# A change to a kernel

A Trainium2 kernel in raw Bass. Each change is traced through the code before it is run; then its result is given, and at the end why.

## The inputs

From the reference program:

~~~python
kernel_name = 'mk_xattn_seq_d1_seqx_r4_2e50fa'
_drawn_inputs = setup_inputs
def setup_inputs(seed: int=0):
    np.random.seed(seed)
    _w = jnp.asarray
    def _rec_inputs():
        import jax
        import jax.numpy as jnp
        _rk = jax.random.key(seed)
        x = -0.000125 + 0.9999 * jax.random.normal(jax.random.fold_in(_rk, 1), (8, 512, 512), jnp.float32)
        _lenS = 512 - jax.random.randint(jax.random.fold_in(_rk, 7), (8,), 0, max(1, 512 // 4) + 1, jnp.int32)
        _lenS2 = 1601 - jax.random.randint(jax.random.fold_in(_rk, 8), (8,), 0, max(1, 1601 // 4) + 1, jnp.int32)
        _ctx_1024P = jax.random.normal(jax.random.fold_in(_rk, 11), (8, 16, 256), jnp.float32)
        _ctx_1024c = jax.random.dirichlet(jax.random.fold_in(_rk, 511), 0.3 * jnp.ones((16,), jnp.float32), (8, 1601))
        _ctx_1024t = jnp.einsum('bsk,bkd->bsd', _ctx_1024c, _ctx_1024P)
        _ctx_1024t = _ctx_1024t * jax.lax.rsqrt(jnp.mean(jnp.square(_ctx_1024t)) + 1e-12) * 0.953939
        ctx_1024 = 4.13588e-05 + 0.999923 * (_ctx_1024t + 0.3 * jax.random.normal(jax.random.fold_in(_rk, 611), (8, 1601, 256), jnp.float32))
        return (x, ctx_1024)
    x, ctx_1024 = _rec_inputs()
    def _L0_xattn_setup():
        import jax, jax.numpy as jnp
        import numpy as np
        EPS = 1e-06
        def _rmsnorm(x, w):
            var = jnp.mean(jnp.square(x), axis=-1, keepdims=True)
            return x * jax.lax.rsqrt(var + EPS) * w
        key = jax.random.key(seed)
        ks = jax.random.split(key, 6)
        B, N, M = (4, 1024, 512)
        d_model, memory_dim = (512, 256)
        hidden_states = jax.random.normal(ks[0], (B, N, d_model), dtype=jnp.float32)
        memory = jax.random.normal(ks[1], (B, M, memory_dim), dtype=jnp.float32)
        W_mem = jax.random.normal(ks[2], (d_model, memory_dim), dtype=jnp.float32) / np.sqrt(memory_dim)
        W_gate = jax.random.normal(ks[3], (d_model, 2 * d_model), dtype=jnp.float32) / np.sqrt(2 * d_model)
        b_gate = jax.random.normal(ks[4], (d_model,), dtype=jnp.float32) * 0.01
        norm_w = jnp.ones((d_model,), dtype=jnp.float32)
        return {'hidden_states': hidden_states, 'memory': memory, 'W_mem': W_mem, 'W_gate': W_gate, 'b_gate': b_gate, 'norm_w': norm_w}
    _L0_xattn_all = _L0_xattn_setup()
    _L0_xattn_in = {k: v for k, v in _L0_xattn_all.items() if k in ('W_mem', 'W_gate', 'b_gate', 'norm_w')}
    del _L0_xattn_all
    return {'x': x, 'ctx_1024': ctx_1024, 'L0_xattn_W_mem': _L0_xattn_in['W_mem'], 'L0_xattn_W_gate': _L0_xattn_in['W_gate'], 'L0_xattn_b_gate': _L0_xattn_in['b_gate'], 'L0_xattn_norm_w': _L0_xattn_in['norm_w']}
def setup_inputs(seed=0):
    import zlib
    import numpy as np
    out = dict(_drawn_inputs(seed))
    spreads = {'L0_xattn_norm_w': (1.0, 0.2)}
    factors = {'L0_xattn_b_gate': 51.813}
    for name, (base, spread) in spreads.items():
        noise = np.random.default_rng([zlib.crc32(name.encode()), seed]).standard_normal(out[name].shape)
        drawn = base * np.exp(spread * noise) if base else spread * noise
        out[name] = jnp.asarray(drawn.astype(out[name].dtype))
    for name, factor in factors.items():
        out[name] = (out[name] * factor).astype(out[name].dtype)
    return out
~~~

## The kernel

This version passes the check below. Parts that the changes do not touch are left out, as marked.

~~~python
import math
from contextlib import ExitStack
import concourse.bass as bass
from concourse import mybir
ALU = mybir.AluOpType
ACT = mybir.ActivationFunctionType
AX = mybir.AxisListType
F32 = mybir.dt.float32
F32R = mybir.dt.float32r
P = 128
BLOCK = 32
BLOCKS = P // BLOCK
EPS = 1e-6
def xattn_kernel(nc: bass.Bass, x, mem, w, wg, b_gate, norm_w, out):
    B, N, D = x.shape
    _, M, C = mem.shape
    NT = N // P
    DT = D // P
    CT = C // P
    MT = -(-M // P)
    LAST = M - (MT - 1) * P
    MP = -(-MT // 2)
    TMP_RING = 4
    LO_RING = 10
    RAW_PAIRS = 4
    ROW_BLOCKS = -(-M // BLOCK)
    BEHIND = P - LAST
    REST = LAST - BEHIND
    assert N == 512 and D == 512 and C == 256 and MT % 2 == 1 and M % BLOCK == 1
    def rows(t):
        return P if t < MT - 1 else LAST
    with ExitStack() as ctx:
        def sb(name, shape, dt=F32):
            return ctx.enter_context(nc.sbuf_tensor(name, shape, dt))
        def sem(name):
            return ctx.enter_context(nc.semaphore(name))
# ... lines 37 to 41 left out
        mem_raw = sb("mem_raw", [P, 2 * RAW_PAIRS, C])
# ... lines 43 to 56 left out
        gate = sb("gate", [P, NT, D])
        x_again = sb("x_again", [P, 2, D])
        w_hi = sb("w_hi", [P, DT, C], F32R)
        w_lo = sb("w_lo", [P, DT, C], F32R)
# ... lines 61 to 66 left out
        bias_rows = sb("bias_rows", [P, D])
        norm_rows = sb("norm_rows", [P, D])
        run = sb("run", [P, N])
        psum_rows = sb("psum_rows", [P, N])
        ident = sb("ident", [P, P])
        fused = sb("fused", [P, NT, D + 1])
        squares_out = sb("squares_out", [P, D + 1])
        col_max = sb("col_max", [P, N // BLOCK])
        pair_max = sb("pair_max", [P // 2, N // BLOCK])
        row_max = sb("row_max", [P, N // BLOCK])
        r_sum = sb("r_sum", [P, NT])
        sum_parts = sb("sum_parts", [P, N // BLOCK])
        sum_pairs = sb("sum_pairs", [P // 2, N // BLOCK])
        p_total = sb("p_total", [P, NT])
        r_half = sb("r_half", [P, NT])
        sq_sum = sb("sq_sum", [P, NT])
        r_rms = sb("r_rms", [P, NT])
        minus_half = sb("minus_half", [P, NT])
        wg2t_hi, wg2t_lo = p_lo[:, 2 : 2 + DT, :], p_lo[:, 2 + DT : 2 + 2 * DT, :]
        w_raw = x_again[:, :, :].rearrange("p a (k c) -> p (a k) c", c=C)
        wg_raw = [(gate, fused)[i // 2][:, 2 * (i % 2) : 2 * (i % 2) + 2, 0:D] for i in range(DT)]
        bank = [ctx.enter_context(nc.psum_tensor(f"bank{i}", [P, 512], F32)) for i in range(8)]
        U_BANK, S_BANK, MAX_BANK, G_BANK, CTX_BANK = 0, 2, 3, 4, 6
        QX_BANKS = (2, 4)
        GX_BANKS = (0, 1, 2, 4)
        TAIL_G_BANKS, TAIL_CTX_BANKS = (4, 5, 2, 3), (6, 7, 0, 1)
        def gx_bank(j, first):
            return bank[QX_BANKS[j % 2] if first else GX_BANKS[j]]
        def g_bank(j, tail):
            return bank[TAIL_G_BANKS[j] if tail else G_BANK + j % 2]
        def ctx_bank(j, tail):
            return bank[TAIL_CTX_BANKS[j] if tail else CTX_BANK + j % 2]
        def x_bank(k, first):
            return bank[(6, 7, 3, 0)[k] if first else CTX_BANK + k % 2]
        def tile_columns(ap, k, tiles):
            if len(ap.shape) == 2:
                return ap.rearrange("p (t f) -> p t f", t=tiles)[:, k, :]
            return ap.rearrange("p a (t f) -> p a t f", t=tiles)[:, :, k, :]
        SUM_BANK = 7
        def s_bank(t):
            return bank[S_BANK + t % 3]
        def mt_bank(p):
            return bank[5 + p % 2]
        in_x, in_w, in_wg, in_rows = sem("in_x"), sem("in_w"), sem("in_wg"), sem("in_rows")
        in_x_first = [sem(f"in_x_first{k}") for k in range(NT)]
        in_mem = [sem(f"in_mem{p}") for p in range(MP)]
        stacked = sem("stacked")
        in_blocks = [sem(f"in_blocks{g}") for g in range(2)]
        in_x_again = [sem(f"in_x_again{i}") for i in range(2)]
        fused_free = [sem(f"fused_free{j}") for j in range(NT)]
        cleared, ready_ident, ready_pad = sem("cleared"), sem("ready_ident"), sem("ready_pad")
        w_split_hi, w_split_lo = sem("w_split_hi"), sem("w_split_lo")
        pe_wt, wt_split_hi, wt_split_lo = sem("pe_wt"), sem("wt_split_hi"), sem("wt_split_lo")
        pe_mt, pe_s = sem("pe_mt"), sem("pe_s")
        max_blocks, max_paired, max_joined = sem("max_blocks"), sem("max_paired"), sem("max_joined")
        max_doubled, max_copied, max_spread = sem("max_doubled"), sem("max_copied"), sem("max_spread")
        pe_ctx, pe_g, pe_gx = sem("pe_ctx"), sem("pe_g"), sem("pe_gx")
        pe_xt, pe_q, pe_u = sem("pe_xt"), sem("pe_q"), sem("pe_u")
        pe_u_first = sem("pe_u_first")
        s_copied, mt_has_hi, mem_has_hi = sem("s_copied"), sem("mt_has_hi"), sem("mem_has_hi")
        exp_done, p_has_hi, xt_has_hi = sem("exp_done"), sem("p_has_hi"), sem("xt_has_hi")
        q_has_hi, u_has_hi = sem("q_has_hi"), sem("u_has_hi")
        tanh_done, squares_done = sem("tanh_done"), sem("squares_done")
        xt_done, mt_done = sem("xt_done"), sem("mt_done")
        run_done, mt_has_lo, mem_has_lo = sem("run_done"), sem("mt_has_lo"), sem("mem_has_lo")
        col_max_done, shifted = sem("col_max_done"), sem("shifted")
        p_has_lo, xt_has_lo, q_has_lo = sem("p_has_lo"), sem("xt_has_lo"), sem("q_has_lo")
        u_has_lo, gx_done, r_first, r_done = sem("u_has_lo"), sem("gx_done"), sem("r_first"), sem("r_done")
        z_done, gated, fused_done = sem("z_done"), sem("gated"), sem("fused_done")
        root_done, out_done = sem("root_done"), sem("out_done")
        ready_half = sem("ready_half")
        scaled = sem("scaled")
        sum_blocks, sum_reduced, sum_paired, summed = (
            sem("sum_blocks"), sem("sum_reduced"), sem("sum_paired"), sem("summed"))
        normed, normed_last, tail_done = sem("normed"), sem("normed_last"), sem("tail_done")
        p_added = sem("p_added")
        WT, WG2T, WG1T, V = range(0, 2), range(2, 6), range(6, 10), range(10, 12)
        FUSED_FREED_AT = [(V[0], 0), (V[0], 1), (V[0], 2), (V[1], 0)]
        WG2T_AT = [7, 8, 9, 10]
        X_AT = [6, 7, 9, 10]
        X_BLOCKS_AT = [4, 5, 7, 8]
        MEM_BLOCKS_AT = [10, 11]
        QUERY_AT = 9
        WARM_BEFORE_X = [12, 4, 0, 0]
        ADD_AT = [11, 12]
        SPLIT_BY_SCORES = {0: [0], 2: [1], 4: [2], 5: [3], 6: [4, 5]}
        SPLIT_BY_SOFTMAX = {5: [6]}
        LATE_SPLITS = {6: [4], 10: [5, 6]}
        BIAS_AT = [3, 4, 10, 10]
        ON_POOL = 2
        def mem_in_bank(engine, b, p):
            if isinstance(b, int) and b == 0 and p < 2:
                engine.wait_ge(pe_mt, p + 1)
            else:
                engine.wait_ge(mt_done, MP * b + p - 1)
        def mem_pair(p):
            n, slot = min(2, MT - 2 * p), 2 * (p % RAW_PAIRS)
            return slice(2 * p, 2 * p + n), slice(slot, slot + n), (P if n == 2 else LAST)
        def weight_bank(g):
            return bank[(1, 7, 0, 1, 7, 0, 4, 5, 6, 7, 0, 1)[g]]
        block = ctx.enter_context(nc.Block())
        @block.sync
        def _(sp):
            def load_x(b):
                for k in range(DT):
                    for a in range(BLOCKS):
                        d = k * P + a * BLOCK
                        src = x[b, :, d : d + BLOCK].rearrange("(r j) i -> j r i", j=BLOCK)
                        sp.dma_start(x_blocks[a * BLOCK : (a + 1) * BLOCK, k, :, :], src).then_inc(in_x, 16)
            def load_mem_blocks(b, g):
                r0, r1 = ((0, 4 * P // BLOCK), (4 * P // BLOCK, ROW_BLOCKS - 1))[g]
                for c in range(CT):
                    for a in range(BLOCKS):
                        f = c * P + a * BLOCK
                        src = mem[b, r0 * BLOCK : r1 * BLOCK, f : f + BLOCK].rearrange("(r j) i -> j r i", j=BLOCK)
                        sp.dma_start(mem_blocks[a * BLOCK : (a + 1) * BLOCK, c, r0:r1, :], src).then_inc(in_blocks[g], 16)
                if g == 1:
                    sp.dma_start(mem_blocks[0:P:BLOCK, :, r1, :],
                                 mem[b, M - 1, :].rearrange("(c a i) -> a c i", c=CT, i=BLOCK)).then_inc(in_blocks[g], 16)
            def load_mem(b, p):
                slot = 2 * (p % RAW_PAIRS)
                if p < MP - 1:
                    src = mem[b, 2 * p * P : (2 * p + 2) * P, :].rearrange("(t p) c -> p t c", p=P)
                    sp.dma_start(mem_raw[:, slot : slot + 2, :], src).then_inc(in_mem[p], 16)
                else:
                    sp.dma_start(mem_raw[0:LAST, slot, :], mem[b, (MT - 1) * P : M, :]).then_inc(in_mem[p], 16)
                    sp.dma_start(mem_raw[LAST:P, slot, :], mem[b, (MT - 1) * P : (MT - 1) * P + BEHIND, :]
                                 ).then_inc(in_mem[p], 16)
            def stack_last_tile(b):
                def copy(dst, src):
                    sp.dma_start(dst.bitcast(F32), src.bitcast(F32)).then_inc(stacked, 16)
                t, behind = MT - 1, slice(LAST, LAST + REST)
                sp.wait_ge(mem_has_lo, MP * (b + 1))
                copy(mem_lo[behind, t, :], mem_hi[BEHIND:LAST, t, :])
                sp.wait_ge(p_has_lo, MT * (b + 1))
# ... lines 202 to 204 left out
            def load_mem_again(b, p):
                behind = p - RAW_PAIRS if p >= RAW_PAIRS else min(p + RAW_PAIRS, MP - 1) - MP
                sp.wait_ge(mem_has_lo, MP * b + behind + 1)
                load_mem(b, p)
            def load_x_again(b, j):
                sp.dma_start(x_again[:, j % 2, :], x[b, j * P : (j + 1) * P, :]).then_inc(in_x_again[j % 2], 16)
            def store(b, j):
                sp.wait_ge(out_done, NT * b + j + 1)
                sp.dma_start(out[b, j * P : (j + 1) * P, :], fused[:, j, 0:D]).then_inc(fused_free[j], 16)
            def iteration(b, last):
                if not last:
                    sp.wait_ge(xt_done, DT * b)
                    load_x(b + 1)
                    sp.wait_ge(mt_done, MP * b)
                    load_mem_blocks(b + 1, 0)
                load_x_again(b - 1, 0)
                load_x_again(b - 1, 1)
                for p in range(RAW_PAIRS, MP):
                    load_mem_again(b, p)
                if not last:
                    sp.wait_ge(mt_done, MP * b + MP - 2)
                    load_mem_blocks(b + 1, 1)
                for j in range(2, NT):
                    sp.wait_ge(fused_done, NT * (b - 1) + j - 1)
                    load_x_again(b - 1, j)
                if not last:
                    for p in range(RAW_PAIRS):
                        load_mem_again(b + 1, p)
                    stack_last_tile(b)
                    for j in range(NT):
                        store(b - 1, j)
            for j in range(NT):
                sp.dma_start(x_raw[:, j, :], x[0, j * P : (j + 1) * P, :]).then_inc(in_x_first[j], 16)
# ... lines 238 to 244 left out
                sp.dma_start(wg_raw[i], wg[i * P : (i + 1) * P, :].rearrange("p (a f) -> p a f", a=2)).then_inc(in_wg, 16)
            sp.dma_start(bias_rows[:, :], b_gate.partition_broadcast(P)).then_inc(in_rows, 16)
            sp.dma_start(norm_rows[:, :], norm_w.partition_broadcast(P)).then_inc(in_rows, 16)
            load_mem_blocks(1, 0)
            for p in range(RAW_PAIRS, MP):
                load_mem_again(0, p)
            sp.wait_ge(mt_done, MP - 2)
            load_mem_blocks(1, 1)
            sp.wait_ge(pe_xt, DT)
            load_x(1)
            for p in range(RAW_PAIRS):
                load_mem_again(1, p)
            with sp.Fori(1, B - 1) as b:
                iteration(b, False)
            iteration(B - 1, True)
            sp.wait_ge(fused_done, NT * (B - 1))
            load_x_again(B - 1, 0)
            load_x_again(B - 1, 1)
            for j in range(3):
                store(B - 2, j)
            sp.wait_ge(fused_done, NT * (B - 1) + 1)
            load_x_again(B - 1, 2)
            store(B - 2, 3)
            sp.wait_ge(fused_done, NT * (B - 1) + 2)
            load_x_again(B - 1, 3)
            for j in range(2):
                sp.wait_ge(tail_done, j + 1)
                sp.dma_start(out[B - 1, j * P : (j + 1) * P, :], fused[:, j, 0:D]).then_inc(fused_free[j], 16)
            sp.wait_ge(out_done, NT * (B - 1) + 1)
            sp.dma_start(out[B - 1, 2 * P : 3 * P, :], fused[:, 2, 0:D]).then_inc(fused_free[2], 16)
            sp.wait_ge(out_done, NT * (B - 1) + 2)
            sp.dma_start(out[B - 1, 3 * P : 4 * P, 0 : D // 2], fused[:, 3, 0 : D // 2]).then_inc(fused_free[3], 16)
            for j in range(NT):
                sp.wait_ge(fused_free[j], 16 * (B + 2 if j == NT - 1 else B + 1))
        @block.tensor
        def _(pe):
            def product(dst, terms, start=True, stop=True):
                n = len(terms)
                for i, (a_hi, a_lo, b_hi, b_lo) in enumerate(terms):
                    nc.tensor.matmul(dst, a_hi, b_hi, start=(start and i == 0), stop=False)
                    nc.tensor.matmul(dst, a_hi, b_lo, start=False, stop=False)
                    last = nc.tensor.matmul(dst, a_lo, b_hi, start=False, stop=(stop and i == n - 1))
                return last
            def keep_warm(n):
                for _ in range(n):
                    nc.tensor.transpose(weight_bank(WT[0])[:, 0:P], ident[:, :], ident[:, :])
            def transpose_first_x():
                for j in range(NT):
                    keep_warm(WARM_BEFORE_X[j])
                    pe.wait_ge(in_x_first[j], 16)
                    for k in range(DT):
                        last = nc.tensor.transpose(x_bank(k, True)[:, j * P : (j + 1) * P],
                                                   tile_columns(x_raw[:, j, :], k, DT), ident[:, :])
                        if j == NT - 1:
                            last.then_inc(pe_xt, 1)
            def query(c, ks):
                last = product(bank[QX_BANKS[c]][:, :], [
                    (w_hi[:, k, c * P : (c + 1) * P], w_lo[:, k, c * P : (c + 1) * P], xt_hi[:, k, :], xt_lo[:, k, :])
                    for k in ks], start=(ks[0] == 0), stop=(ks[-1] == DT - 1))
                if ks[-1] == DT - 1:
                    last.then_inc(pe_q, 1)
            def transpose_first_mem(p):
                pe.wait_ge(in_mem[p], 16)
                for c in range(CT):
                    for t in range(2 * p, 2 * p + 2):
                        at = c * 2 * P + (t % 2) * P
                        last = nc.tensor.transpose(mt_bank(p)[:, at : at + P], tile_columns(mem_raw[:, t, :], c, CT),
                                                   ident[:, :])
                last.then_inc(pe_mt, 1)
            def score(b, t):
                p, m = t // 2, (t % 2) * P
                pe.wait_ge(mt_has_lo, MP * b + p + 1)
                if t >= 3:
                    pe.wait_ge(s_copied, MT * b + t - 2)
# ... lines 319 to 326 left out
            def scores(b, first):
                for t in range(MT):
                    score(b, t)
                    if first and t in WG2T_AT:
                        if t == WG2T_AT[0]:
                            pe.wait_ge(in_wg, 16 * DT)
                        weights(WG2T[WG2T_AT.index(t)])
            def gate_context(b, j):
                if j == 0:
                    pe.wait_ge(u_has_lo, CT * (b + 1))
                    pe.wait_ge(mt_has_lo, MP * (b + 2))
                    pe.wait_ge(s_copied, MT * (b + 1) + MT - 1)
                if j >= 2:
# ... lines 340 to 344 left out
            def tail_gate(j, c):
# ... lines 346 to 355 left out
                if c == CT - 1:
                    last.then_inc(pe_g, 1)
            def context(b, j, tail=False, halves=range(CT)):
                if j == 1:
                    pe.wait_ge(sum_reduced, b + 1)
# ... lines 361 to 395 left out
            def weighted(b, t, columns=range(CT)):
                if t % 2 == 0:
                    pe.wait_ge(mem_has_lo, MP * b + t // 2 + 1)
                pe.wait_ge(p_has_lo, MT * b + t + 1)
                r = rows(t)
# ... lines 401 to 410 left out
            def weights(g, ks=range(DT)):
# ... lines 412 to 417 left out
                if g in V:
                    c = g - V[0]
                    cs = slice(c * P, (c + 1) * P)
                    for k in ks:
                        last = product(dst[:, :], [(w_hi[:, k, cs], w_lo[:, k, cs], wg2t_hi[:, k, :], wg2t_lo[:, k, :])],
                                       start=(k == 0), stop=(k == DT - 1))
                        if (g, k) in FUSED_FREED_AT:
                            last.then_inc(fused_free[FUSED_FREED_AT.index((g, k))], 16)
                else:
                    for i in range(DT):
# ... lines 428 to 437 left out
            def iteration(b, first, last):
                scores(b, first)
                if first:
                    pe.wait_ge(mt_has_lo, MP)
                    pe.wait_ge(s_copied, MT - 1)
                    pe.wait_ge(wt_split_lo, WG2T[-1] + 1)
                    for g in WG1T:
                        weights(g)
                    weights(V[0])
                    weights(V[1])
                    pe.wait_ge(wt_split_lo, len(WT) + len(WG2T) + len(WG1T))
                else:
                    gate_context(b - 1, 0)
                    context(b - 1, 0)
                    gate_context(b - 1, 1)
                    context(b - 1, 1)
                    for j in (2, 3):
                        gate_context(b - 1, j)
                    for j in (2, 3):
                        context(b - 1, j)
                for j in range(NT):
                    gate_x(b, j, first)
                if first:
                    pe.wait_ge(wt_split_lo, V[-1] + 1)
                else:
                    pe.wait_ge(gx_done, NT * b + 2)
                for t in range(MT - 2 if last else MT):
                    if first or t < MT - 1:
                        weighted(b, t)
                    else:
                        weighted_last_tile(b)
                    if t == QUERY_AT and not last:
                        pe.wait_ge(xt_has_lo, DT * (b + 2))
                        pe.wait_ge(gx_done, NT * (b + 1))
                        for c in range(CT):
                            query(c, range(DT))
                if last:
                    for c in range(CT):
                        weighted(b, MT - 2, [c])
                        weighted(b, MT - 1, [c])
# ... lines 478 to 509 left out
        def _(act):
            def copy(dst, src):
                return nc.scalar.activation(dst, src, ACT.Copy)
            def mt_hi_part(b, p):
                mem_in_bank(act, b, p)
                if p >= 2:
                    act.wait_ge(pe_s, MT * b + 2 * p - 2)
                elif not (isinstance(b, int) and b == 0):
                    act.wait_ge(pe_s, MT * b)
                n = 2 * P if p < MP - 1 else LAST
                copy(mt_hi[:, p % 2, :, 0:n], mt_bank(p)[:, :].rearrange("p (c m) -> p c m", c=CT)[:, :, 0:n]
                     ).then_inc(mt_has_hi, 1)
            def mem_hi_part(b, p, first):
                if p == 0 and not first:
                    act.wait_ge(pe_u, MT * b)
                act.wait_ge(in_mem[p], (16 if p < MP - 1 else 32) * (b + 1))
                ts, raw, r = mem_pair(p)
                r = P
                copy(mem_hi[0:r, ts, :], mem_raw[0:r, raw, :]).then_inc(mem_has_hi, 1)
            def copy_s(b, t):
                act.wait_ge(pe_s, MT * b + t + 1)
                copy(s[0 : rows(t), t, :], s_bank(t)[0 : rows(t), :]).then_inc(s_copied, 1)
            def exp(b, t, first):
                act.wait_ge(shifted, MT * b + t + 1)
                if t >= TMP_RING:
                    act.wait_ge(p_has_lo, MT * b + t - TMP_RING + 1)
                    act.wait_ge(p_added, (MT - 1) * b + max(t - TMP_RING, 1))
                elif not first:
                    act.wait_ge(p_has_lo, MT * b)
                    act.wait_ge(p_added, (MT - 1) * b)
                r = rows(t)
                nc.scalar.activation(p_tmp[0:r, t % TMP_RING, :], s[0:r, t, :], ACT.Exp,
                                     scale=float(D) ** -0.5).then_inc(exp_done, 1)
            def p_hi_part(b, t):
                act.wait_ge(exp_done, MT * b + t + 1)
                r = rows(t)
                copy(p_hi[0:r, t, :], p_tmp[0:r, t % TMP_RING, :]).then_inc(p_has_hi, 1)
            def softmax(b, t, first):
                if t < MT:
                    exp(b, t, first)
                if t >= 1:
                    p_hi_part(b, t - 1)
            def scale_gate(b, j):
                act.wait_ge(tanh_done, NT * b + j + 1)
                act.wait_ge(r_done, b + 1)
                nc.scalar.activation(gate[:, j, :], gate[:, j, :], ACT.Identity, bias=r_half[:, j : j + 1],
                                     scale=r_half[:, j : j + 1]).then_inc(scaled, 1)
            def tanh(b, j):
                act.wait_ge(z_done, NT * b + j + 1)
                nc.scalar.activation(gate[:, j, :], gate[:, j, :], ACT.Tanh, scale=0.5).then_inc(tanh_done, 1)
            def squares(b, j):
                act.wait_ge(fused_done, NT * b + j + 1)
                if j >= 1:
                    act.wait_ge(squares_done, NT * b + j)
                nc.scalar.activation(squares_out[:, :], fused[:, j, 0 : D + 1], ACT.Square, scale=float(D) ** -0.5,
                                     accum_out=sq_sum[:, j : j + 1]).then_inc(squares_done, 1)
            def scale_by_root(j):
                act.wait_ge(normed, j + 1)
                act.wait_ge(root_done, B + j)
                nc.scalar.activation(fused[:, j, 0:D], gate[:, j, :], ACT.Copy,
                                     scale=r_rms[:, j : j + 1]).then_inc(tail_done, 1)
            def xt_hi_part(b, k, first):
                if first:
                    act.wait_ge(pe_xt, k + 1)
                else:
                    act.wait_ge(xt_done, DT * (b - 1) + k + 1)
                if k == 0 and not first:
                    act.wait_ge(pe_gx, NT * b)
                copy(xt_hi[:, k, :], x_bank(k, first)[:, :]).then_inc(xt_has_hi, 1)
            def q_hi_part(b, c):
                act.wait_ge(pe_q, CT * b + c + 1)
                copy(q_hi[:, c, :], bank[QX_BANKS[c]][:, :]).then_inc(q_has_hi, 1)
            def u_hi_part(b, c):
                if c == 0:
                    act.wait_ge(pe_u_first, b + 1)
                else:
                    act.wait_ge(pe_u, MT * (b + 1))
                copy(u_hi[:, c, :], bank[U_BANK + c][:, :]).then_inc(u_has_hi, 1)
# ... lines 588 to 598 left out
            def iteration(b, first, last):
                for p in range(MP):
                    copy_s(b, 2 * p)
                    if p + 2 < MP:
                        mt_hi_part(b, p + 2)
                    if 2 * p + 1 < MT:
                        copy_s(b, 2 * p + 1)
                    for t in (2 * p, 2 * p + 1):
                        if first and t in WG2T_AT:
                            weights(WG2T[WG2T_AT.index(t)])
                    for q in SPLIT_BY_SCORES.get(p, []):
                        mem_hi_part(b, q, first)
                if first:
                    for g in WG1T:
                        weights(g)
                    for t in range(MT + 1):
                        for q in SPLIT_BY_SOFTMAX.get(t, []):
                            mem_hi_part(b, q, first)
                        softmax(b, t, first)
                        if t < len(V):
                            weights(V[t])
                        if not last and t - 1 in X_AT:
                            xt_hi_part(b + 1, X_AT.index(t - 1), False)
                        if not last and t == 12:
                            q_hi_part(b + 1, 0)
                            q_hi_part(b + 1, 1)
                else:
                    for j in range(ON_POOL):
                        tanh(b - 1, j)
                        scale_gate(b - 1, j)
                    for t in range(MT + 1):
                        for q in SPLIT_BY_SOFTMAX.get(t, []):
                            mem_hi_part(b, q, first)
                        softmax(b, t, first)
                        if t in (2, 3):
                            tanh(b - 1, t)
                        if t == 1:
                            squares(b - 1, 0)
                        if t == 3:
                            squares(b - 1, 1)
                        if t == MT:
                            squares(b - 1, 2)
                            squares(b - 1, 3)
                        if not last and t - 1 in X_AT:
                            xt_hi_part(b + 1, X_AT.index(t - 1), False)
                    if not last:
                        mt_hi_part(b + 1, 0)
                        mt_hi_part(b + 1, 1)
                        q_hi_part(b + 1, 0)
                        q_hi_part(b + 1, 1)
                if first:
                    mt_hi_part(b + 1, 0)
                    mt_hi_part(b + 1, 1)
                for c in range(CT):
                    u_hi_part(b, c)
            act.dma_start(w_raw, w.rearrange("(k p) c -> p k c", k=DT)).then_inc(in_w, 16)
            act.wait_ge(in_w, 16)
            for c in range(CT):
                copy(w_hi[:, :, c * P : (c + 1) * P], tile_columns(w_raw, c, CT)).then_inc(w_split_hi, 1)
            for k in range(DT):
                xt_hi_part(0, k, True)
            mt_hi_part(0, 0)
            weights(WT[0])
            for c in range(CT):
                q_hi_part(0, c)
            mt_hi_part(0, 1)
            weights(WT[1])
            iteration(0, True, False)
            with act.Fori(1, B - 1) as b:
                iteration(b, False, False)
            iteration(B - 1, False, True)
            tanh(B - 1, 0)
            tanh(B - 1, 1)
            squares(B - 1, 0)
            tanh(B - 1, 2)
            scale_by_root(0)
            squares(B - 1, 1)
            tanh(B - 1, 3)
            scale_by_root(1)
            squares(B - 1, 2)
            squares(B - 1, 3)
            act.wait_ge(normed_last, 1)
            act.wait_ge(root_done, B + 3)
            nc.scalar.activation(fused[:, 3, D // 2 : D], gate[:, 3, D // 2 : D], ACT.Copy,
                                 scale=r_rms[:, 3:4]).then_inc(tail_done, 1)
            act.wait_ge(tail_done, 3)
            act.dma_start(out[B - 1, 3 * P : 4 * P, D // 2 : D], fused[:, 3, D // 2 : D]).then_inc(fused_free[3], 16)
        @block.vector
        def _(dve):
            def lo_part(dst, src, hi):
                return nc.vector.tensor_tensor(dst, src, hi.bitcast(F32), ALU.subtract)
            def blocks(ap):
                return ap.rearrange("p (r i) -> p r i", i=BLOCK)
            def running_max(b, t):
                dve.wait_ge(s_copied, MT * b + t + 1)
                r = rows(t)
                if t == 1:
                    a = s[0:r, 0, :]
                else:
                    a = run[0:r, :]
                    dve.wait_ge(run_done, (MT - 1) * b + t - 1)
                nc.vector.tensor_tensor(run[0:r, :], a, s[0:r, t, :], ALU.max).then_inc(run_done, 1)
            def mt_lo_part(b, p):
                dve.wait_ge(mt_has_hi, MP * b + p + 1)
                n = 2 * P if p < MP - 1 else LAST
                lo_part(mt_lo[:, p % 2, :, 0:n], mt_bank(p)[:, :].rearrange("p (c m) -> p c m", c=CT)[:, :, 0:n],
                        mt_hi[:, p % 2, :, 0:n]).then_inc(mt_has_lo, 1)
            def mem_lo_part(b, p):
                dve.wait_ge(mem_has_hi, MP * b + p + 1)
                ts, raw, r = mem_pair(p)
                lo_part(mem_lo[0:r, ts, :], mem_raw[0:r, raw, :], mem_hi[0:r, ts, :]).then_inc(mem_has_lo, 1)
            def column_max(b):
                dve.wait_ge(s_copied, MT * (b + 1))
                dve.wait_ge(run_done, (MT - 1) * (b + 1))
                nc.vector.transpose(blocks(bank[S_BANK][:, :]), blocks(run[:, :])).then_inc(max_blocks, 1)
                dve.wait_ge(max_blocks, b + 1)
                nc.vector.tensor_reduce(col_max[:, :], blocks(bank[S_BANK][:, :]), AX.X, ALU.max).then_inc(col_max_done, 1)
# ... lines 716 to 725 left out
            def spread_max(b):
                dve.wait_ge(max_copied, b + 1)
                nc.vector.transpose(blocks(bank[MAX_BANK][:, :]),
                                    row_max[:, :].unsqueeze(2).broadcast_to([P, N // BLOCK, BLOCK])).then_inc(max_spread, 1)
            def shift(b, t):
                if t == 0:
                    dve.wait_ge(max_spread, b + 1)
                r = rows(t)
                nc.vector.tensor_tensor(s[0:r, t, :], s[0:r, t, :], bank[MAX_BANK][0:r, :],
                                        ALU.subtract).then_inc(shifted, 1)
            def p_lo_part(b, t):
                dve.wait_ge(p_has_hi, MT * b + t + 1)
                if t >= LO_RING:
                    dve.wait_ge(pe_u, MT * b + t - LO_RING + 1)
                r = rows(t)
                lo_part(p_lo[0:r, t % LO_RING, :], p_tmp[0:r, t % TMP_RING, :], p_hi[0:r, t, :]).then_inc(p_has_lo, 1)
            def softmax(b, t, with_x):
                if t + 3 < MT:
                    shift(b, t + 3)
                if with_x and t in X_AT:
                    xt_lo_part(b + 1, X_AT.index(t))
                p_lo_part(b, t)
            def add_bias(b, j, first):
                dve.wait_ge(pe_gx, NT * b + j + 1)
                if not first:
                    dve.wait_ge(gated, NT * (b - 1) + j + 1)
                nc.vector.tensor_tensor(gate[:, j, :], gx_bank(j, first)[:, :], bias_rows[:, :],
                                        ALU.add).then_inc(gx_done, 1)
            def xt_lo_part(b, k, first=False):
                dve.wait_ge(xt_has_hi, DT * b + k + 1)
                lo_part(xt_lo[:, k, :], x_bank(k, first)[:, :], xt_hi[:, k, :]).then_inc(xt_has_lo, 1)
            def q_lo_part(b, c):
                dve.wait_ge(q_has_hi, CT * b + c + 1)
                lo_part(q_lo[:, c, :], bank[QX_BANKS[c]][:, :], q_hi[:, c, :]).then_inc(q_has_lo, 1)
            def u_lo_part(b, c):
                dve.wait_ge(u_has_hi, CT * b + c + 1)
                lo_part(u_lo[:, c, :], bank[U_BANK + c][:, :], u_hi[:, c, :]).then_inc(u_has_lo, 1)
            def transpose_sums(b, last=False):
                dve.wait_ge(p_added, (MT - 1) * (b + 1))
                if last:
                    dve.wait_ge(gated, NT * b)
                else:
                    dve.wait_ge(xt_has_lo, DT * (b + 2))
                nc.vector.transpose(blocks(bank[SUM_BANK][:, :]), blocks(psum_rows[:, :])).then_inc(sum_blocks, 1)
            def reduce_sums(b):
                dve.wait_ge(sum_blocks, b + 1)
                nc.vector.tensor_reduce(sum_parts[:, :], blocks(bank[SUM_BANK][:, :]), AX.X, ALU.add).then_inc(sum_reduced, 1)
            def join_sums(b):
                dve.wait_ge(sum_reduced, b + 1)
                nc.vector.tensor_tensor(sum_pairs[:, :], sum_parts[0 : P // 2, :], sum_parts[P // 2 : P, :],
                                        ALU.add).then_inc(sum_paired, 1)
                dve.wait_ge(sum_paired, b + 1)
                pairs = sum_pairs[:, :].rearrange("p (j a) -> p a j", a=BLOCKS)
                for a in range(BLOCKS):
                    nc.vector.tensor_tensor(p_total[a * BLOCK : (a + 1) * BLOCK, :], pairs[0:BLOCK, a, :],
                                            pairs[BLOCK : 2 * BLOCK, a, :], ALU.add).then_inc(summed, 1)
            def reciprocal(b):
                dve.wait_ge(summed, BLOCKS * (b + 1))
                nc.vector.reciprocal(r_sum[:, :], p_total[:, :]).then_inc(r_first, 1)
                dve.wait_ge(r_first, b + 1)
                nc.vector.tensor_scalar(r_half[:, :], r_sum[:, :], 0.5, None, ALU.mult).then_inc(r_done, 1)
            def gate_input(b, j, tail=False):
                dve.wait_ge(pe_g, NT * b + j + 1)
                nc.vector.scalar_tensor_tensor(gate[:, j, :], g_bank(j, tail)[:, :], r_sum[:, j : j + 1],
                                               gate[:, j, :], ALU.mult, ALU.add).then_inc(z_done, 1)
            def transpose_x(b, k):
                if k >= 2:
                    dve.wait_ge(xt_has_lo, DT * b + k - 1)
                dve.wait_ge(in_x, 16 * DT * BLOCKS * b)
                nc.vector.transpose(x_bank(k, False)[:, :].rearrange("p (r i) -> p r i", i=BLOCK),
                                    x_blocks[:, k, :, :]).then_inc(xt_done, 1)
            def transpose_mem(b, p):
# ... lines 798 to 801 left out
                else:
                    dve.wait_ge(mt_has_lo, MP * b + p - 1)
                    dve.wait_ge(in_blocks[1], 16 * (CT * BLOCKS + 1) * (b + 1))
                r0, r1 = 2 * p * P // BLOCK, min(2 * (p + 1) * P // BLOCK, ROW_BLOCKS)
# ... lines 806 to 808 left out
            def transpose_next(b, t, first):
# ... lines 810 to 816 left out
                if t in MEM_BLOCKS_AT:
                    if t == MEM_BLOCKS_AT[0] and not first:
                        dve.wait_ge(z_done, NT * b)
                    transpose_mem(b + 1, MEM_BLOCKS_AT.index(t))
            def gate_ctx(b, j, tail=False):
                dve.wait_ge(pe_ctx, NT * b + j + 1)
                dve.wait_ge(fused_free[j], 16 * (b + 1))
                if j < ON_POOL and not tail:
                    dve.wait_ge(scaled, ON_POOL * b + j + 1)
                    nc.vector.tensor_tensor(fused[:, j, 0:D], gate[:, j, :], ctx_bank(j, tail)[:, :],
                                            ALU.mult).then_inc(gated, 1)
                    return
                dve.wait_ge(tanh_done, NT * b + j + 1)
                nc.vector.scalar_tensor_tensor(fused[:, j, 0:D], gate[:, j, :], 1.0, ctx_bank(j, tail)[:, :],
                                               ALU.add, ALU.mult).then_inc(gated, 1)
            def add_x(b, j):
                dve.wait_ge(gated, NT * b + j + 1)
                if j >= ON_POOL:
                    dve.wait_ge(fused_done, NT * b + ON_POOL)
                dve.wait_ge(in_x_again[j % 2], 16 * (2 * b + j // 2 + 1))
                dve.wait_ge(r_done, b + 1)
                nc.vector.scalar_tensor_tensor(fused[:, j, 0:D], fused[:, j, 0:D], r_half[:, j : j + 1],
                                               x_again[:, j % 2, :], ALU.mult, ALU.add).then_inc(fused_done, 1)
            def output(b, j):
                nc.vector.scalar_tensor_tensor(fused[:, j, 0:D], fused[:, j, 0:D], r_rms[:, j : j + 1], norm_rows[:, :],
                                               ALU.mult, ALU.mult).then_inc(out_done, 1)
            def weights(g):
                dve.wait_ge(wt_split_hi, g + 1)
                if g in WG2T:
                    hi, lo = wg2t_hi[:, g - WG2T[0], :], wg2t_lo[:, g - WG2T[0], :]
                elif g in WG1T:
                    hi, lo = wg1t_hi[:, g - WG1T[0], :], wg1t_lo[:, g - WG1T[0], :]
                elif g in WT:
                    hi, lo = wt_hi[:, g - WT[0], :], wt_lo[:, g - WT[0], :]
                else:
                    hi, lo = v_hi[:, g - V[0], :], v_lo[:, g - V[0], :]
                lo_part(lo, weight_bank(g)[:, :], hi).then_inc(wt_split_lo, 1)
            def iteration(b, first, last):
                transpose_mem(b, 2)
                for p in range(MP):
                    if p >= 1:
                        running_max(b, 2 * p)
                    if p + 2 < MP:
                        mt_lo_part(b, p + 2)
                    if p + 3 < MP:
                        transpose_mem(b, p + 3)
                    if 2 * p + 1 < MT:
                        running_max(b, 2 * p + 1)
                    if not first and p == 1:
                        reduce_sums(b - 1)
                    if not first and p == 3:
                        join_sums(b - 1)
                    if not first and p == 5:
                        reciprocal(b - 1)
                    for t in (2 * p, 2 * p + 1):
                        if first and t in WG2T_AT:
                            weights(WG2T[WG2T_AT.index(t)])
                    for q in (SPLIT_BY_SCORES if p < MP - 1 or first else {}).get(p, []):
# ... lines 875 to 893 left out
                else:
# ... lines 895 to 918 left out
                    if not last:
                        mt_lo_part(b + 1, 0)
                        mt_lo_part(b + 1, 1)
                        dve.wait_ge(root_done, b)
                        for j in range(NT):
                            output(b - 1, j)
# ... lines 925 to 933 left out
                else:
                    transpose_sums(b, True)
                    reduce_sums(b)
                    join_sums(b)
                    u_lo_part(b, 0)
                    dve.wait_ge(root_done, b)
                    output(b - 1, 0)
                    u_lo_part(b, 1)
                    reciprocal(b)
                    output(b - 1, 1)
                    output(b - 1, 2)
            nc.vector.memset(mem_blocks[:, :, ROW_BLOCKS - 1, :], 0.0).then_inc(ready_pad, 1)
            dve.wait_ge(w_split_hi, CT)
# ... lines 947 to 949 left out
            for k in range(DT):
                xt_lo_part(0, k, True)
            mt_lo_part(0, 0)
            weights(WT[0])
            for c in range(CT):
                q_lo_part(0, c)
            mt_lo_part(0, 1)
            weights(WT[1])
            iteration(0, True, False)
            with dve.Fori(1, B - 1) as b:
                iteration(b, False, False)
            iteration(B - 1, False, True)
            gate_input(B - 1, 0, True)
            gate_input(B - 1, 1, True)
            gate_ctx(B - 1, 0, True)
            add_x(B - 1, 0)
            gate_input(B - 1, 2, True)
            output(B - 2, 3)
            gate_ctx(B - 1, 1, True)
            add_x(B - 1, 1)
            gate_input(B - 1, 3, True)
            for j in (2, 3):
                gate_ctx(B - 1, j, True)
                add_x(B - 1, j)
            dve.wait_ge(fused_done, NT * B)
            nc.vector.tensor_tensor(gate[:, 3, :], fused[:, 3, 0:D], norm_rows[:, :], ALU.mult).then_inc(normed_last, 1)
            dve.wait_ge(root_done, B + 2)
            output(B - 1, 2)
            dve.wait_ge(normed_last, 1)
            dve.wait_ge(root_done, B + 3)
            nc.vector.tensor_scalar(fused[:, 3, 0 : D // 2], gate[:, 3, 0 : D // 2], r_rms[:, 3:4], None,
                                    ALU.mult).then_inc(out_done, 1)
        @block.gpsimd
        def _(pool):
            def add_p(b, t, first):
                pool.wait_ge(exp_done, MT * b + t + 1)
                r = rows(t)
                if t == 1:
                    if not first:
                        pool.wait_ge(sum_blocks, b)
                    a = p_tmp[0:r, 0, :]
                else:
                    pool.wait_ge(p_added, (MT - 1) * b + t - 1)
                    a = psum_rows[0:r, :]
                nc.gpsimd.tensor_tensor(psum_rows[0:r, :], a, p_tmp[0:r, t % TMP_RING, :], ALU.add).then_inc(p_added, 1)
            def root(b):
                pool.wait_ge(squares_done, NT * (b + 1))
                nc.gpsimd.tensor_tensor(r_rms[:, :], sq_sum[:, :], minus_half[:, :], ALU.pow).then_inc(root_done, 1)
            def add_x(b, j):
                pool.wait_ge(gated, NT * b + j + 1)
                pool.wait_ge(in_x_again[j], 16 * (2 * b + 1))
                nc.gpsimd.tensor_tensor(fused[:, j, 0:D], fused[:, j, 0:D], x_again[:, j, :], ALU.add).then_inc(fused_done, 1)
            def scale_by_norm(j):
                pool.wait_ge(fused_done, NT * (B - 1) + j + 1)
                nc.gpsimd.tensor_tensor(gate[:, j, :], fused[:, j, 0:D], norm_rows[:, :], ALU.mult).then_inc(normed, 1)
            def tail_root(j):
                pool.wait_ge(squares_done, NT * (B - 1) + j + 1)
                c = slice(j, j + 1)
                nc.gpsimd.tensor_tensor(r_rms[:, c], sq_sum[:, c], minus_half[:, c], ALU.pow).then_inc(root_done, 1)
            nc.gpsimd.memset(ident[:, :], 0.0).then_inc(cleared, 1)
            pool.wait_ge(cleared, 1)
            nc.gpsimd.affine_select(out=ident[:, :], in_=ident[:, :], compare_op=ALU.not_equal, fill=1.0, base=0,
                                    pattern=[[-1, P]], channel_multiplier=1).then_inc(ready_ident, 1)
            nc.gpsimd.memset(minus_half[:, :], -0.5).then_inc(ready_half, 1)
            nc.gpsimd.memset(fused[:, :, D : D + 1], math.sqrt(EPS * D)).then_inc(ready_half, 1)
            pool.wait_ge(ready_half, 2)
            for t in range(1, MT):
                add_p(0, t, True)
            with pool.Fori(1, B) as b:
                for j in range(ON_POOL):
                    add_x(b - 1, j)
                for t in range(1, MT):
                    add_p(b, t, False)
                root(b - 1)
            for j in (0, 1):
                scale_by_norm(j)
                tail_root(j)
            tail_root(2)
            tail_root(3)
_INS = ["x", "ctx_1024", "L0_xattn_W_mem", "L0_xattn_W_gate", "L0_xattn_b_gate", "L0_xattn_norm_w"]
_OUTS = [((8, 512, 512), "float32")]
def kernel(**inputs):
    import numpy as _np
    import concourse.bacc as _bacc
    from concourse import mybir as _mybir
    from concourse.bass_utils import run_bass_kernel_spmd as _run
    nc = _bacc.Bacc("TRN2", target_bir_lowering=False, num_devices=1, dynamic_dma_scratch_size=1024)
    arrays, args = {}, []
    for name in _INS:
        a = _np.ascontiguousarray(inputs[name])
        arrays[f"in_{name}_dram"] = a
        args.append(nc.dram_tensor(f"in_{name}_dram", a.shape, _mybir.dt.from_np(a.dtype), kind="ExternalInput").ap())
    for i, (shape, dtype) in enumerate(_OUTS):
        dt = _mybir.dt.from_np(_np.dtype(dtype))
        args.append(nc.dram_tensor(f"out_{i}_dram", shape, dt, kind="ExternalOutput").ap())
# ... lines 1045 to 1048 left out
~~~

## The check

Each version is built for the chip and then run in the instruction-level simulator with its race detector on. The run must end, and the outputs must be finite and agree with the reference within bounds. A version can fail by a data race, a semaphore race, a deadlock, NaN or inf, wrong values, a read of memory that it has not written, or a refusal by the build. The simulator fills memory that was never written with NaN and refuses most reads of bytes that still belong to an earlier tile. The race detector takes semaphore waits and drains, with what follows from them, as order. Queue order serves between TensorE's matmuls and transposes, except in the row-tile case below; on another engine it does not order a compute instruction's write after an earlier compute instruction's read, whatever the distance. It also counts as data races, when nothing orders them, two engines on one PSUM bank and 32-partition quadrant, reads included; two matmuls from different row tiles of one tiling mode into one bank and quadrant; and two Pool instructions in which different Q7 cores both read or both write the same 16 partitions, the cores being counted from each operand's start partition. A wait on an engine's compute instruction covers its earlier compute instructions. Most reads of SBUF or PSUM bytes last written under another tensor's name are refused, padding included.

## Change 1, to the kernel above

~~~diff
--- before.py
+++ after.py
@@ -83,6 +83,7 @@
         r_rms = sb("r_rms", [P, NT])
         minus_half = sb("minus_half", [P, NT])
         wg2t_hi, wg2t_lo = p_lo[:, 2 : 2 + DT, :], p_lo[:, 2 + DT : 2 + 2 * DT, :]
+        x_tail = mem_raw[:, 0:4, :].rearrange("p (j a) c -> p j (a c)", a=2)
         w_raw = x_again[:, :, :].rearrange("p a (k c) -> p (a k) c", c=C)
         wg_raw = [(gate, fused)[i // 2][:, 2 * (i % 2) : 2 * (i % 2) + 2, 0:D] for i in range(DT)]
         bank = [ctx.enter_context(nc.psum_tensor(f"bank{i}", [P, 512], F32)) for i in range(8)]
@@ -257,22 +258,22 @@
             with sp.Fori(1, B - 1) as b:
                 iteration(b, False)
             iteration(B - 1, True)
+            sp.wait_ge(mem_has_lo, MP * B)
+            for j in (2, 3):
+                sp.dma_start(x_tail[:, j - 2, :], x[B - 1, j * P : (j + 1) * P, :]).then_inc(in_x_again[j % 2], 16)
             sp.wait_ge(fused_done, NT * (B - 1))
             load_x_again(B - 1, 0)
             load_x_again(B - 1, 1)
             for j in range(3):
                 store(B - 2, j)
-            sp.wait_ge(fused_done, NT * (B - 1) + 1)
-            load_x_again(B - 1, 2)
-            store(B - 2, 3)
-            sp.wait_ge(fused_done, NT * (B - 1) + 2)
-            load_x_again(B - 1, 3)
+            sp.wait_ge(tail_done, 1)
+            sp.dma_start(out[B - 2, 3 * P : 4 * P, :], fused[:, 3, 0:D]).then_inc(fused_free[3], 16)
             for j in range(2):
-                sp.wait_ge(tail_done, j + 1)
+                sp.wait_ge(tail_done, j + 2)
                 sp.dma_start(out[B - 1, j * P : (j + 1) * P, :], fused[:, j, 0:D]).then_inc(fused_free[j], 16)
+            sp.wait_ge(out_done, NT * (B - 1))
+            sp.dma_start(out[B - 1, 2 * P : 3 * P, :], fused[:, 2, 0:D]).then_inc(fused_free[2], 16)
             sp.wait_ge(out_done, NT * (B - 1) + 1)
-            sp.dma_start(out[B - 1, 2 * P : 3 * P, :], fused[:, 2, 0:D]).then_inc(fused_free[2], 16)
-            sp.wait_ge(out_done, NT * (B - 1) + 2)
             sp.dma_start(out[B - 1, 3 * P : 4 * P, 0 : D // 2], fused[:, 3, 0 : D // 2]).then_inc(fused_free[3], 16)
             for j in range(NT):
                 sp.wait_ge(fused_free[j], 16 * (B + 2 if j == NT - 1 else B + 1))
@@ -564,7 +565,7 @@
                 nc.scalar.activation(squares_out[:, :], fused[:, j, 0 : D + 1], ACT.Square, scale=float(D) ** -0.5,
                                      accum_out=sq_sum[:, j : j + 1]).then_inc(squares_done, 1)
             def scale_by_root(j):
-                act.wait_ge(normed, j + 1)
+                act.wait_ge(normed, j + 2)
                 act.wait_ge(root_done, B + j)
                 nc.scalar.activation(fused[:, j, 0:D], gate[:, j, :], ACT.Copy,
                                      scale=r_rms[:, j : j + 1]).then_inc(tail_done, 1)
@@ -667,6 +668,9 @@
             with act.Fori(1, B - 1) as b:
                 iteration(b, False, False)
             iteration(B - 1, False, True)
+            act.wait_ge(normed, 1)
+            act.wait_ge(root_done, B - 1)
+            nc.scalar.activation(fused[:, 3, 0:D], run[:, :], ACT.Copy, scale=r_rms[:, 3:4]).then_inc(tail_done, 1)
             tanh(B - 1, 0)
             tanh(B - 1, 1)
             squares(B - 1, 0)
@@ -681,7 +685,7 @@
             act.wait_ge(root_done, B + 3)
             nc.scalar.activation(fused[:, 3, D // 2 : D], gate[:, 3, D // 2 : D], ACT.Copy,
                                  scale=r_rms[:, 3:4]).then_inc(tail_done, 1)
-            act.wait_ge(tail_done, 3)
+            act.wait_ge(tail_done, 4)
             act.dma_start(out[B - 1, 3 * P : 4 * P, D // 2 : D], fused[:, 3, D // 2 : D]).then_inc(fused_free[3], 16)
         @block.vector
         def _(dve):
@@ -829,14 +833,15 @@
                 dve.wait_ge(tanh_done, NT * b + j + 1)
                 nc.vector.scalar_tensor_tensor(fused[:, j, 0:D], gate[:, j, :], 1.0, ctx_bank(j, tail)[:, :],
                                                ALU.add, ALU.mult).then_inc(gated, 1)
-            def add_x(b, j):
+            def add_x(b, j, tail=False):
                 dve.wait_ge(gated, NT * b + j + 1)
-                if j >= ON_POOL:
+                if j >= ON_POOL and not tail:
                     dve.wait_ge(fused_done, NT * b + ON_POOL)
-                dve.wait_ge(in_x_again[j % 2], 16 * (2 * b + j // 2 + 1))
+                dve.wait_ge(in_x_again[j % 2], 16 * (2 * b + (2 if tail else j // 2 + 1)))
                 dve.wait_ge(r_done, b + 1)
                 nc.vector.scalar_tensor_tensor(fused[:, j, 0:D], fused[:, j, 0:D], r_half[:, j : j + 1],
-                                               x_again[:, j % 2, :], ALU.mult, ALU.add).then_inc(fused_done, 1)
+                                               x_tail[:, j - 2, :] if tail and j >= 2 else x_again[:, j % 2, :],
+                                               ALU.mult, ALU.add).then_inc(fused_done, 1)
             def output(b, j):
                 nc.vector.scalar_tensor_tensor(fused[:, j, 0:D], fused[:, j, 0:D], r_rms[:, j : j + 1], norm_rows[:, :],
                                                ALU.mult, ALU.mult).then_inc(out_done, 1)
@@ -962,15 +967,14 @@
             gate_input(B - 1, 0, True)
             gate_input(B - 1, 1, True)
             gate_ctx(B - 1, 0, True)
-            add_x(B - 1, 0)
+            add_x(B - 1, 0, True)
             gate_input(B - 1, 2, True)
-            output(B - 2, 3)
             gate_ctx(B - 1, 1, True)
-            add_x(B - 1, 1)
+            add_x(B - 1, 1, True)
             gate_input(B - 1, 3, True)
             for j in (2, 3):
                 gate_ctx(B - 1, j, True)
-                add_x(B - 1, j)
+                add_x(B - 1, j, True)
             dve.wait_ge(fused_done, NT * B)
             nc.vector.tensor_tensor(gate[:, 3, :], fused[:, 3, 0:D], norm_rows[:, :], ALU.mult).then_inc(normed_last, 1)
             dve.wait_ge(root_done, B + 2)
@@ -1021,6 +1025,7 @@
                 for t in range(1, MT):
                     add_p(b, t, False)
                 root(b - 1)
+            nc.gpsimd.tensor_tensor(run[:, :], fused[:, 3, 0:D], norm_rows[:, :], ALU.mult).then_inc(normed, 1)
             for j in (0, 1):
                 scale_by_norm(j)
                 tail_root(j)
~~~

### Trace

1. The hunks in order.
 - `x_tail`: a view of `mem_raw[:, 0:4, :]` as [P, 2, 512]. No new bytes.
 - SP tail: waits `mem_has_lo >= MP*B`, loads x tiles 2 and 3 of the last batch into `x_tail` on `in_x_again[0]` and `[1]`, stores out[B-2] tile 3 after `tail_done >= 1`, and shifts the `tail_done` and `out_done` waits.
 - ACT `scale_by_root`: `normed` j+1 becomes j+2.
 - ACT tail: new `fused[:, 3] = run * r_rms[3]`, incrementing `tail_done`.
 - ACT end: `tail_done` 3 becomes 4.
 - DVE `add_x`: a tail flag that drops the Pool wait, raises the `in_x_again` wait and reads `x_tail`.
 - DVE tail: `output(B-2, 3)` removed, tail flags passed.
 - Pool: new `run = fused[:, 3] * norm_rows`, incrementing `normed`.

2. Constants: B=8, NT=4, M=1601, MT=13, LAST=65, MP=7, RAW_PAIRS=4. `x_tail` spans slots 0 to 3 of `mem_raw`; the last two dims are contiguous there, so (a c) merges into 512 floats, matching D.

3. Are slots 0 to 3 free? In batch 7 pair 4 uses slots 0,1, pair 5 slots 2,3 and pair 6 slot 4. Readers are `mem_hi_part` on ACT and `mem_lo_part` on DVE. The latter waits `mem_has_hi`, which follows `in_mem`. `mem_has_lo` totals 7*8 = 56 = MP*B. `sp.wait_ge(mem_has_lo, MP * B)` therefore orders the overwrite after both reads and after the earlier loads. The data side of this view closes.

4. Can SP stall there? `mem_lo_part(7, 6)` needs pair 6, already issued by `load_mem_again(7, 6)`. DVE's `gate_ctx(6, j)` needs `fused_free[j] >= 112`: one initial increment and stores of batches 0 to 5 give 7*16 = 112, all issued in the loop. The loads of x tiles 2 and 3 of batch 6 are issued before the new wait. No cycle appears in the printed lines.

5. Counts of `in_x_again[0]`. Each batch 0 to 6 gives two loads, so 14*16 = 224 after `load_x_again(6, 2)`. The `x_tail` load takes it to 240 and `load_x_again(7, 0)` to 256. Tail `add_x(7, j)` waits 16*(14+2) = 256, the full total, so mixing of the last two is harmless to that wait.

6. What of the earlier wait, non-tail `add_x(6, 2)`, which waits 16*(12 + 1 + 1) = 224? Before batch 6's second load the value is 208. Increment candidates are `load_x_again(6, 2)`, issued after `fused_done >= 25`, and the new `x_tail` load on the same semaphore. SP issues them with only `fused_done >= 26` (before load 3) and `mem_has_lo >= 56` between them. Does either imply that load 2 has landed, or that DVE has passed its 224 wait? `fused_done` 25 and 26 are Pool's `add_x(6, 0)` and `(6, 1)`, which wait only for the first loads. Not a completion of load 2.

7. `mem_has_lo >= 56` would order it only if DVE runs `add_x(6, 2)` before `mem_lo_part(7, 6)`. The loop body that places them is left out. The tables are printed: `LATE_SPLITS = {6: [4], 10: [5, 6]}` and `ADD_AT = [11, 12]`. DVE's score loop drops pairs 4 and 5 at p = 6 when not first, so LATE_SPLITS is their place in the softmax loop. The index fits: PE's `weighted` needs pair 4 from t=8 and pair 5 from t=10. ADD_AT has two entries, for the two tiles not on Pool, and ACT does `squares(b-1, 2)` and `(b-1, 3)` only at t == MT. So `mem_lo_part(7, 6)` falls at t=10 and `add_x(6, 2)`, `add_x(6, 3)` at t=11 and 12, after the event that releases SP.

8. With that order, `x_tail` loads can be in flight while `load_x_again(6, 2)` and `(6, 3)` are also in flight, and the 224 waits on both semaphores are still ahead. The Trainium skill's DMA page states that DMAs on one queue are not ordered in completion, and that two in flight on one semaphore let a wait pass on the other's early increments. So 224 can be met by a mixture, and `x_again` read before it has landed. On timing the old load has long finished, but nothing orders it. The old code waited `fused_done >= 28` before any batch 7 load on these semaphores, which follows both 224 waits; the new loads sit before that line.

9. `fused_done` and Pool: tail `add_x` is all DVE, after `fused_done` 28, so dropping the ON_POOL wait is harmless. Tile 2 waits its own `gated` and 256.

10. New Pool multiply: `fused[:, 3]` was written by `add_x(6, 3)`; Pool's `root(6)` waited `squares_done >= 28`, which follows `fused_done` 28. `run` was last read by `column_max(7)`; Pool's `add_p(7, t)` waited `exp_done`, which follows `shifted`, `max_spread` and `max_blocks`. All operands are SBUF, F32, legal for Pool. The wait for `norm_rows` is in left-out lines, so its order rests on DVE's unseen `in_rows` wait.

11. New ACT copy: `normed >= 1` orders the `run` read and the overwrite of `fused[:, 3]` after Pool's read, and through `squares_done` 28 after ACT's own read. `root_done >= 7` is `root(6)`. `tail_root(3)` rewrites column 3 only after `squares_done` 32, later on ACT's queue. Closed.

12. `fused[:, 3]` reuse: `gate_ctx(7, 3)` waits `fused_free[3] >= 128`; 112 plus the new store gives 128. The store waits `tail_done >= 1`. The final total is 160 = 16*(B+2). `tail_done` runs 1, 2, 3, 4, fitting waits 2, 3 and 4. `out_done` reaches 27 in batch 6, 28 with `output(7, 2)` and 29 with the half tile, fitting 28 and 29. `normed` gives 2 and 3 for tiles 0 and 1. No stall.

13. Weighing: data accesses and totals close, and `mem_has_lo >= 56` covers the new `mem_raw` overwrite. The remaining fault is the sharing of `in_x_again[0]` and `[1]` by the early `x_tail` loads with the unfinished batch 6 loads. It depends on the placement inferred from LATE_SPLITS and ADD_AT, whose lines are left out. The forecast is a semaphore race at the 224 waits, with the possibly stale `x_again` read as its consequence.

Verdict before the run: it fails with a semaphore race (chance of passing: 17 in 100).

### Result

The version failed with a semaphore race.

~~~text
SemaphoreRace: SP (I-423) increments semaphore 118:in_x_again0 from 224 to 240 and is not ordered after DVE (I-3128)'s wait for it >= 224, which can be met by SP (I-419) (incremented it to 224) and also by this update: on hardware the wait may pass after either.
~~~

## Trying a fix

Step 8 found this fault: on in_x_again0, I-423 is the early x_tail load (224 to 240), I-419 the batch 6 load of tile 2, and I-3128's wait for 224 the one in add_x(6, 2). Separate semaphores keep the loads early; in_x_again1 needs the same cure.

~~~diff
--- before.py
+++ after.py
@@ -115,4 +115,5 @@
         in_blocks = [sem(f"in_blocks{g}") for g in range(2)]
         in_x_again = [sem(f"in_x_again{i}") for i in range(2)]
+        in_x_tail = [sem(f"in_x_tail{i}") for i in range(2)]
         fused_free = [sem(f"fused_free{j}") for j in range(NT)]
         cleared, ready_ident, ready_pad = sem("cleared"), sem("ready_ident"), sem("ready_pad")
@@ -261,5 +262,5 @@
             sp.wait_ge(mem_has_lo, MP * B)
             for j in (2, 3):
-                sp.dma_start(x_tail[:, j - 2, :], x[B - 1, j * P : (j + 1) * P, :]).then_inc(in_x_again[j % 2], 16)
+                sp.dma_start(x_tail[:, j - 2, :], x[B - 1, j * P : (j + 1) * P, :]).then_inc(in_x_tail[j - 2], 16)
             sp.wait_ge(fused_done, NT * (B - 1))
             load_x_again(B - 1, 0)
@@ -838,5 +839,8 @@
                 if j >= ON_POOL and not tail:
                     dve.wait_ge(fused_done, NT * b + ON_POOL)
-                dve.wait_ge(in_x_again[j % 2], 16 * (2 * b + (2 if tail else j // 2 + 1)))
+                if tail and j >= 2:
+                    dve.wait_ge(in_x_tail[j - 2], 16)
+                else:
+                    dve.wait_ge(in_x_again[j % 2], 16 * (2 * b + j // 2 + 1))
                 dve.wait_ge(r_done, b + 1)
                 nc.vector.scalar_tensor_tensor(fused[:, j, 0:D], fused[:, j, 0:D], r_half[:, j : j + 1],
~~~

Each new semaphore gets one load and one wait for 16. Each in_x_again semaphore then ends at 240, the count that add_x(7, 0) and add_x(7, 1) await; its last load follows fused_done 28, hence both waits for 224. The mem_raw overwrite stays behind mem_has_lo 56. Two more semaphores should fit the 256 on the core, of which some are reserved. The risk is a hidden second fault in the new Pool, ACT or store chain, whose printed counts close. Chance of passing: 88 in 100.

The patched version passed the check.

The run confirms that separate semaphores remove the race and that no second fault follows; the patched version was not run on a chip. The patch cures the fault: each wait again has its own increments. It keeps the early loads, adds no ordering and costs two semaphores. Both `in_x_again` semaphores shared the slip and both are mended, though no run tested either alone.

## Why change 1 failed

An increment that a wait does not count is safe if it is ordered after that wait, or after the increments the wait counted; the early load was ordered after neither. The race detector's message names that pair. Before the change, `sp.wait_ge(fused_done, NT * (B - 1))` stood in front of the first batch 7 load on these semaphores.

A chip can be harmed as well: by the Trainium skill's DMA page, early increments of a second DMA in flight can fill the count, and `x_again` could be read before it has landed.

The trace in hindsight. Steps 6 to 8 decided it: 208 before the second batch 6 load, 224 as the wait, and no order from `fused_done` 25 or 26 or from `mem_has_lo` 56. Step 7 inferred where `mem_lo_part(7, 6)` and `add_x(6, 2)` stand from `LATE_SPLITS` and `ADD_AT`, since the calls are left out; the message settles that the order is missing. Step 8's timing remark was a guess that no run tested. Step 10 left the order of `norm_rows` to unseen lines, and the patched version, which keeps that Pool multiply, passes.

To carry over. When a DMA is moved earlier on a semaphore that it shares with other loads, list each wait still pending on that semaphore whose count does not include that DMA, and check that the issuing queue has waited for something that proves it passed, or that the loads it counts have landed; a wait added to free the destination buffer need not do so.
